# A change to a kernel

A Trainium2 kernel in raw Bass. Each change is traced through the code before it is run; then its result is given, and at the end why.

## The kernel

This version passes the check below. Parts that the changes do not touch are left out, as marked.

~~~python
import concourse.bass as bass
from concourse import mybir
from contextlib import ExitStack
N, E = 500, 16500
D, DE0, DE1 = 256, 128, 64
H0, KH = 64, 32
HEADS, C = 8, 32
EPS = 1e-5
P = 128
NB, NP = 4, 125
A = 2
STEPS = -(-E // (P * A * 2))
GR = 2 * STEPS
CH = GR * A
# ... lines 15 to 20 left out
WIN = 6
# ... lines 22 to 31 left out
XW = KI * WIN
CS = CH * WIN
ROUNDS = -(-N // WIN)
# ... lines 35 to 41 stand in the diff
F = mybir.dt.float32
FR = mybir.dt.float32r
I32 = mybir.dt.int32
ALU = mybir.AluOpType
ACT = mybir.ActivationFunctionType
AX = mybir.AxisListType.X
class Chain:
    def __init__(self, eng, sem):
        self.eng, self.sem, self.n = eng, sem, 0
# ... lines 51 to 54 left out
    def wait(self):
        self.eng.wait_ge(self.sem, self.n)
    def link(self, ins):
        self(ins)
# ... lines 59 to 82 stand in the diff
    ch.link(nc.vector.tensor_scalar(tmp, tmp, -0.5, 1.5, ALU.mult, ALU.add))
    ch.link(nc.vector.tensor_tensor(rs, rs, tmp, ALU.mult))
def build(nc, a, out):
    mtab = nc.dram_tensor("mtab", [N, 2 * H0], F, kind="Internal").ap()
    qtab = nc.dram_tensor("qtab", [N, D], F, kind="Internal").ap()
    ktab = nc.dram_tensor("ktab", [N + WIN1, 2 * D], F, kind="Internal").ap()
# ... lines 89 to 92 left out
    lo_i_d = nc.dram_tensor("lo_i_d", [CH], I32, kind="Internal").ap()
    lo_d = nc.dram_tensor("lo_d", [CH], F, kind="Internal").ap()
    span_d = nc.dram_tensor("span_d", [CH], F, kind="Internal").ap()
    node_d = nc.dram_tensor("node_d", [CS], F, kind="Internal").ap()
    ctx = ExitStack()
    with ctx:
        def sb(name, shape, dt=F, c=ctx):
            return c.enter_context(nc.sbuf_tensor(name, shape, dt))
# ... lines 101 to 105 left out
        s.ps = [psum[:, i, :] for i in range(8)]
        s.ident = sb("ident", [P, P])
        s.xres = sb("xres", [NP, NB, D])
# ... lines 109 to 114 left out
        s.lo_i = sb("lo_i", [1, CH], I32)
        s.start = sb("start", [1, CH], I32)
        s.node = sb("node", [PC, NPC])
        s.wn = sb("wn", [P, STEPS])
        s.wn0 = sb("wn0", [P, STEPS])
        s.iota_n = sb("iota_n", [P, N])
        s.iota_w = sb("iota_w", [P, WIN])
# ... lines 122 to 128 stand in the diff
        s.T0 = sb("T0", [KI, H0])
        stage_nodes0(nc, a, s, mtab, lo_d, lo_i_d, span_d, node_d, src_d, dst_d, ktab, vtab)
        stage_edges0(nc, a, s, mtab, eh_d)
        s.QT = sb("QT", [NP, NB, 2, D], FR)
# ... lines 133 to 145 left out
def stage_nodes0(nc, a, s, mtab, lo_d, lo_i_d, span_d, node_d, src_d, dst_d, ktab, vtab):
    with ExitStack() as ctx:
        def sb(name, shape, dt=F):
# ... lines 149 to 174 stand in the diff
        drf = sb("drf", [STEPS, C4, P])
        srf = sb("srf", [STEPS, C4, P])
        lo = sb("lo", [STEPS, C4])
        lo_i = sb("lo_ii", [STEPS, C4], I32)
        lox = sb("lox", [STEPS, C4, R1])
        hi = sb("hi", [STEPS, C4])
        span = sb("span", [STEPS, C4])
        nodes = sb("nodes", [STEPS, C4, WIN])
        lob = sb("lob", [P, CH])
        dst_i = sb("dst_i", [P, CH], I32)
        spans = sb("spans", [1, CH])
# ... lines 186 to 190 left out
        zero = sb("zero_rows", [WIN1, 2 * D])
        lox_ready = sem("lox_ready")
        wn_done = sem("wn_done")
# ... lines 194 to 199 stand in the diff
        edge_in = sem("edge_in")
# ... lines 201 to 238 stand in the diff
            act.dma_start(s.kw1[:, :], a["kw1"]).then_inc(edge_in, 16)
            act.dma_start(s.kb1[:, :], a["kb1"]).then_inc(edge_in, 16)
# ... lines 241 to 264 stand in the diff
            ch(nc.gpsimd.memset(s.ident[:, :], 0.0))
            ch(nc.gpsimd.iota(s.iota_n[:, :], pattern=[[1, N]], base=0, channel_multiplier=0, allow_small_or_imprecise_dtypes=True))
            ch(nc.gpsimd.iota(s.iota_w[:, :], pattern=[[1, WIN]], base=0, channel_multiplier=0, allow_small_or_imprecise_dtypes=True))
# ... lines 268 to 273 stand in the diff
        @block.vector
# ... lines 275 to 280 stand in the diff
            nc.vector.tensor_copy(srf[:, :, :], sr[:, :, :]).then_inc(rows_ready, 1)
            ch.wait()
            ch(nc.vector.tensor_reduce(lo[:, :], drf[:, :, :], AX, ALU.min))
            ch.link(nc.vector.tensor_reduce(hi[:, :], drf[:, :, :], AX, ALU.max))
            ch(nc.vector.tensor_copy(lo_i[:, :], lo[:, :]))
            ch(nc.vector.tensor_tensor(span[:, :], hi[:, :], lo[:, :], ALU.subtract))
# ... lines 287 to 324 stand in the diff
            ve.wait_ge(wn_done, 1)
            ch(nc.vector.tensor_scalar(s.wn[:, :], s.ps[3][:, 0:STEPS], slot[:, :], None, ALU.add))
            ch(nc.vector.tensor_scalar(s.wn0[:, :], s.ps[3][:, 0:STEPS], slot[:, :], None, ALU.add))
            ve.wait_ge(win_in, 64)
            ch(nc.vector.tensor_copy(s.start[:, :], s.lo_i[:, :]))
            ch(nc.vector.tensor_tensor(s.dl[:, :], s.dl[:, :], lob[:, :], ALU.subtract))
            ch.link(nc.vector.tensor_reduce(span1[:, :], spans[:, :], AX, ALU.max))
            for win, rounds in ((WIN, s.rounds), (WIN1, s.rounds1)):
                ch.link(nc.vector.tensor_scalar(over[:, :], s.iota_n[0:1, 0:ROUNDS], float(win), float(win), ALU.mult, ALU.add))
# ... lines 334 to 365 stand in the diff
            return ctx.enter_context(nc.sbuf_tensor(name, shape, dt))
        def sem(name):
            return ctx.enter_context(nc.semaphore(name))
# ... lines 369 to 379 left out
        X = each(sb, "X", [P, A, 2, KI, WIN], FR)
# ... lines 381 to 403 left out
        ut_kept = sem("ut_kept")
        u_done = sem("u_done")
        u_kept = sem("u_kept")
# ... lines 407 to 412 stand in the diff
        FREE = BUF0
        LOADS = sum(SEGMENTS[1:])
        YW = XW + WIN
        def rounds(eng):
# ... lines 417 to 422 stand in the diff
            def store(r, t, u):
                g = t * BUF0 + u
                sp.wait_ge(eh_ready, r * GR + g + (FREE + 1))
                sp.dma_start(eh_d[:, ds(g, 1), :].rearrange("p g e -> p (g e)"), eh[u][:, :].bitcast(F)).then_inc(eh_out[u], 16)
            with sp.Fori(0, rounds(sp)) as r:
# ... lines 428 to 438 left out
                    store(r, STEPS0 - 1, u)
                for u in range(BUF0):
                    sp.wait_ge(eh_out[u], (r + 1) * (16 * STEPS0))
# ... lines 442 to 447 stand in the diff
                        g = t * BUF0 + u
                        pl.wait_ge(idx_ready, r * GR + g + 1)
                        for c in range(A):
                            pl.wait_ge(bt_done, (r * GR + g) * A + c + 1)
                            pl.sem_inc(waited, 1)
                            pl.indirect_dma_start(mg[u][:, c, :].bitcast(F), None, mtab, bass.IndirectOffsetOnAxis(idx[u][:, c:c + 1], 0))\
                              .then_inc(mg_in[u][c], 16)
        @block.tensor
        def _(pe):
# ... lines 457 to 460 left out
            def hidden(r, t, u):
# ... lines 462 to 464 left out
                nc.tensor.matmul(s.ps[3 + u][0:KH, 0:GE], s.kw1[:, :], ea[u][:, 0, :], start=True, stop=True).then_inc(hidT_done, 1)
# ... lines 466 to 489 left out
            def columns(v):
                return slice(SEG_START[v] * STEP_COLS, SEG_START[v + 1] * STEP_COLS)
# ... lines 492 to 546 left out
        def _(act):
# ... lines 548 to 554 left out
            def prepare(r, t, u):
# ... lines 556 to 558 left out
                nc.scalar.activation(hidT[u][:, :], s.ps[3 + u][0:KH, 0:GE], ACT.Relu, bias=s.kb1[:, :]).then_inc(hidT_kept, 1)
# ... lines 560 to 562 left out
                nc.scalar.activation(hi[u][DE1:P, :].bitcast(FR), ea[u][DE1:P, 1, :], ACT.Copy).then_inc(hi_ready, 1)
            def keep(r, t, u):
# ... lines 565 to 569 left out
                nc.scalar.activation(CT[:, ds(at, A * WIN)].rearrange("p (c w) -> p c w", c=A),
                                     s.ps[u][0:KI, 0:A * YW].rearrange("p (c y) -> p c y", c=A)[:, :, XW:YW], ACT.Copy).then_inc(bt_kept, 1)
# ... lines 572 to 577 left out
            def keep_UT(r, v):
                act.wait_ge(ut_done, r * SEGS + (v + 1))
                nc.scalar.activation(UT[:, SEG_START[v] * STEP_COLS:SEG_START[v + 1] * STEP_COLS], s.ps[6][0:H0, 0:SEGMENTS[v] * STEP_COLS],
                                     ACT.Copy).then_inc(ut_kept, 1)
# ... lines 582 to 586 left out
            with act.Fori(0, rounds(act)) as r:
# ... lines 588 to 607 left out
                nc.scalar.activation(U[:, 0, :, :].rearrange("p a j -> p (a j)"), s.ps[7][0:PC, 0:NPC * H0], ACT.Copy).then_inc(u_kept, 1)
# ... lines 609 to 611 left out
        def _(ve):
            ve.sem_inc(eh_ready, FREE)
            ve.sem_inc(wh_ready, FREE)
            with ve.Fori(0, rounds(ve)) as r:
                with ve.Fori(0, STEPS0) as t:
                    for u in range(BUF0):
# ... lines 618 to 624 left out
                        nc.vector.tensor_tensor(wh[u][:, :, 0:KH], s.ps[3 + u][:, GE:GE + A * KH].rearrange("p (a i) -> p a i", a=A),
                                                s.w[:, ds(g * A, A)].unsqueeze(2).to_broadcast([P, A, KH]), ALU.mult).then_inc(wh_ready, 1)
                        ve.wait_ge(wh_ready, n + (FREE + 1))
                        nc.vector.tensor_copy(wp[u][:, 0, :, :].bitcast(FR), wh[u][:, :, :]).then_inc(wp_ready, 1)
                        ve.wait_ge(hi_ready, n + 1)
                        nc.vector.tensor_tensor(eh[u][DE1:P, :], ea[u][DE1:P, 1, :], hi[u][DE1:P, :], ALU.subtract).then_inc(eh_ready, 1)
                        ve.wait_ge(wp_ready, n * 2 + 1)
                        nc.vector.tensor_tensor(wp[u][:, 1, :, :].bitcast(FR), wh[u][:, :, :], wp[u][:, 0, :, :], ALU.subtract).then_inc(wp_ready, 1)
                        ve.wait_ge(wp_ready, n * 2 + 2)
                        for c in range(A):
                            nc.vector.tensor_tensor(X[u][:, c, :, :, :], wp[u][:, :, c, :].unsqueeze(3).to_broadcast([P, 2, KI, WIN]),
                                                    mask[u][:, c, :].unsqueeze(1).unsqueeze(1).to_broadcast([P, 2, KI, WIN]),
                                                    ALU.mult).then_inc(x_ready, 1)
# ... lines 638 to 641 left out
                nc.vector.tensor_tensor(U[:, 1, :, :].rearrange("p a j -> p (a j)"), s.ps[7][0:PC, 0:NPC * H0],
                                        U[:, 0, :, :].rearrange("p a j -> p (a j)").bitcast(F), ALU.subtract).then_inc(u_kept, 1)
# ... lines 644 to 647 left out
                nc.vector.tensor_tensor(s.updT[:, :], s.ps[6][0:H0, 0:N], s.updT[:, :], ALU.add).then_inc(round_done, 1)
                ve.wait_ge(round_done, r + 1)
def stage_nodes1(nc, a, s, qtab, ktab, src_d, dst_d):
    with ExitStack() as ctx:
        def sb(name, shape, dt=F):
# ... lines 653 to 665 stand in the diff
        kf = sb("kf", [NP, NB, D])
        hi_ready = sem("k_hi_ready")
        sum_ready = sem("k_sum_ready")
        q_ready = sem("q_ready")
        updR = sb("updR", [H0, N])
        w_in = sem("w_in")
        vec_in = sem("vec1_in")
        upd_ready = sem("upd_ready")
        out0_done = sem("out0_done")
        h_ready = sem("h1_ready")
        hT_done = sem("h1T_done")
        hT_ready = sem("h1T_ready")
        qkv_done = sem("qkv_done")
        k_ready = sem("k_ready")
        We = sb("We", [P, D])
# ... lines 681 to 690 stand in the diff
            sp.dma_start(vec[:, :, :].rearrange("p a d -> p (a d)"), a["vecs1"].to_broadcast([NP, len(VECS1) * D])).then_inc(vec_in, 16)
            for i, n in enumerate(("Wk", "Wq", "Wv")):
                sp.dma_start(W[:, :, i, :], a[n].rearrange("(k p) j -> p k j", p=P)).then_inc(w_in, 16)
# ... lines 694 to 696 left out
            for c in range(2 * A):
                sp.dma_start(s.dstb[c * R1:(c + 1) * R1, :, :], chunks[c:c + 1, :, :].to_broadcast([R1, STEPS, P])).then_inc(rows_in, 16)
            sp.dma_start(s.srcb[:, :, :], src_d.rearrange("(t c e) -> c t e", c=2 * A, e=P)[2 * A - 1:2 * A, :, :].to_broadcast([NP, STEPS, P])).then_inc(rows_in, 16)
            sp.wait_ge(rows_in, 16 * (2 * A + 1))
            sp.wait_ge(k_ready, 1)
            sp.dma_start(ktab[0:N, :].rearrange("(b p) d -> p b d", p=NP), s.kparts[:, :, :, :].rearrange("p b h d -> p b (h d)")).then_inc(s.k_out, 16)
            sp.wait_ge(q_ready, 1)
# ... lines 704 to 715 stand in the diff
            act.activation(s.vf[:, :, :].rearrange("p (a b) d -> p a (b d)", a=2), s.psum[0:NP, 0:2, :], ACT.Copy)
        @block.tensor
        def _(pe):
            pe.wait_ge(upd_ready, 1)
            for b in range(NB):
                last = nc.tensor.matmul(s.ps[b // 2][0:NP, (b % 2) * D:(b % 2 + 1) * D], updR[:, b * NP:(b + 1) * NP], s.w2s[:, :],
                                        start=True, stop=True)
            last.then_inc(out0_done, 1)
# ... lines 724 to 730 stand in the diff
            for i in range(3):
# ... lines 732 to 738 stand in the diff
        def _(ve):
            ch = Chain(ve, dve)
            nv = {n: vec[:, i, :] for i, n in enumerate(VECS1)}
            ve.wait_ge(vec_in, 16)
            ch.link(nc.vector.tensor_tensor(kb[:, :], nv["bk"], nv["be"], ALU.add))
            ve.wait_ge(out0_done, 1)
            for b in range(2):
# ... lines 746 to 752 stand in the diff
            nc.vector.tensor_copy(s.Wp[:, 0, :], We[:, :]).then_inc(wh_ready, 1)
            nc.vector.memset(s.alpha[:, :, :], 0.0)
            ve.wait_ge(wh_ready, 1)
            nc.vector.tensor_tensor(s.Wp[:, 1, :], We[:, :], s.Wp[:, 0, :].bitcast(F), ALU.subtract)
            def with_bias(i, bias, to, ready):
                ve.wait_ge(qkv_done, i + 1)
                nc.vector.tensor_tensor(to.rearrange("p (a b) d -> p a b d", a=2), s.psum[0:NP, (4, 6)[i]:(6, 8)[i], :].rearrange("p a (b d) -> p a b d", b=2),
                                        bias.unsqueeze(1).unsqueeze(1).to_broadcast([NP, 2, 2, D]), ALU.add).then_inc(ready, 1)
            with_bias(0, kb[:, :], kf[:, :, :], sum_ready)
            ve.wait_ge(hi_ready, 1)
            nc.vector.tensor_tensor(s.kparts[:, :, 1, :].bitcast(FR), kf[:, :, :], s.kparts[:, :, 0, :], ALU.subtract).then_inc(k_ready, 1)
# ... lines 764 to 767 left out
def stage_scores(nc, a, s, qtab, ktab, vtab, eh_d):
    with ExitStack() as ctx:
        def sb(name, shape, dt=F):
            return ctx.enter_context(nc.sbuf_tensor(name, shape, dt))
        def sem(name):
# ... lines 773 to 779 stand in the diff
        mt = each(sb, "mt", PAIRS, [P, P], FR)
        vb = sb("vb", [NP, NB, D])
        vparts = sb("vparts", [NP, NB, 2, D])
        ohT = each(sb, "ohT", PE_PAIRS, [NP, NB, P], FR)
# ... lines 784 to 790 left out
        v_out = sem("v_out")
# ... lines 792 to 811 left out
        def window(eng, t, u, c, ready=None):
            first = eng.value_load(s.start[0:1, ds((t * BUF1 + u) * A + c, 1)], min_val=0, max_val=N)
            if ready is not None:
                eng.wait_ge(key_done, ready)
# ... lines 816 to 819 left out
        def _(sp):
            sp.wait_ge(s.k_out, 16)
            with sp.Fori(0, rounds(sp)) as r:
                with sp.Fori(0, STEPS1) as t:
                    for v in range(PAIRS):
                        g = t * BUF1 + 2 * v
                        sp.wait_ge(key_done, past(r * GR + g + 1, BUF1))
                        sp.dma_start(eh[v][:, :, :].bitcast(F), eh_d[:, ds(g, 2), :]).then_inc(eh_in[v], 16)
# ... lines 828 to 831 left out
        def _(pl):
            nc.gpsimd.tensor_tensor(vb[:, :, :], s.vf[:, :, :], s.bv[:, :].unsqueeze(1).to_broadcast([NP, NB, D]), ALU.add).then_inc(vb_ready, 1)
            pl.wait_ge(s.q_out, 16)
            with pl.Fori(0, rounds(pl)) as r:
                with pl.Fori(0, STEPS1) as t:
                    for u in range(BUF1):
                        g = t * BUF1 + u
                        pl.wait_ge(pr_ready, past(r * GR + g, BUF1))
                        pl.wait_ge(idx_ready, r * GR + g + 1)
                        pl.sem_inc(waited, 1)
# ... lines 842 to 845 left out
            pl.wait_ge(v_hi_ready, 1)
            nc.gpsimd.tensor_tensor(vparts[:, :, 1, :].bitcast(FR), vb[:, :, :], vparts[:, :, 0, :], ALU.subtract).then_inc(v_ready, 1)
            pl.wait_ge(v_ready, 1)
            pl.dma_start(vtab[0:N, :].rearrange("(b p) d -> p b d", p=NP), vparts[:, :, :, :].rearrange("p b h d -> p b (h d)")).then_inc(v_out, 16)
            pl.wait_ge(v_out, 16)
        @block.scalar
        def _(act):
# ... lines 853 to 859 left out
            def keep_queries(r, t, u):
                g = t * BUF1 + u
                act.wait_ge(q_done, (r * STEPS1 + t) * PE_PAIRS + (u // 2 + PE_PAIRS + 1))
                act.wait_ge(pr_ready, past(r * GR + g, BUF1))
                nc.scalar.activation(qg[u][:, A - 1, :], s.ps[6 + u // 2][:, 0:D], ACT.Copy).then_inc(q_kept, 1)
# ... lines 865 to 871 left out
            act.sem_inc(q_kept, PE_PAIRS)
            act.wait_ge(vb_ready, 1)
            act.activation(vparts[:, :, 0, :].bitcast(FR), vb[:, :, :], ACT.Copy).then_inc(v_hi_ready, 1)
# ... lines 875 to 886 left out
        def _(pe):
            pe.sem_inc(key_done, FREE)
            pe.sem_inc(q_done, PE_PAIRS)
# ... lines 890 to 919 left out
        def _(ve):
# ... lines 921 to 927 left out
            def one_hot(r, t, v):
                ve.wait_ge(q_done, (r * STEPS1 + t) * PE_PAIRS + v + 1)
                nc.vector.tensor_tensor(ohT[v][:, :, :], s.srcb[:, ds(t * PAIRS + v, 1), :].to_broadcast([NP, NB, P]),
                                        s.nodeid[:, :].unsqueeze(2).to_broadcast([NP, NB, P]), ALU.is_equal).then_inc(oh_ready, 1)
            def scores(r, t, u):
                g = t * BUF1 + u
                if (u, A - 1) in PE_Q:
                    ve.wait_ge(qg_in[u], (r * STEPS1 + t) * (16 * (A - 1)) + 16 * (A - 1))
                    ve.wait_ge(q_kept, (r * STEPS1 + t) * PE_PAIRS + (u // 2 + PE_PAIRS + 1))
# ... lines 937 to 940 left out
                nc.vector.tensor_tensor(pr[u % 2][:, :, :], s.psum[:, u % BANKS * A:(u % BANKS + 1) * A, 0:D], qg[u][:, :, :], ALU.mult).then_inc(pr_ready, 1)
            def add(r, t, u):
                g = t * BUF1 + u
                ve.wait_ge(pr_ready, past(r * GR + g, 0))
                nc.vector.tensor_reduce(part_sum[:, ds(g * A, A), :].rearrange("p a h -> p (a h)"),
                                        pr[u % 2][:, :, :].rearrange("p a (h c) -> p (a h) c", c=C), AX, ALU.add).then_inc(alpha_done, 1)
# ... lines 947 to 970 left out
def stage_values(nc, a, s, vtab, out):
    with ExitStack() as ctx:
        def sb(name, shape, dt=F):
            return ctx.enter_context(nc.sbuf_tensor(name, shape, dt))
        def sem(name):
            return ctx.enter_context(nc.semaphore(name))
# ... lines 977 to 1048 left out
        def _(pl):
            part = s.alpha[:, first_pad:, :]
            nc.gpsimd.affine_select(out=part, in_=part, compare_op=ALU.is_ge, fill=-3.0e38, base=E - 1 - first_pad * P,
                                    pattern=[[-P, CH - first_pad], [0, HEADS]], channel_multiplier=-1).then_inc(masked, 1)
            pl.wait_ge(pm_ready, 1)
            nc.gpsimd.partition_all_reduce(am[:, :], pm[:, :], P, bass.bass_isa.ReduceOp.max).then_inc(am_ready, 1)
            pl.sem_inc(pl_ready, FREE)
            with pl.Fori(0, rounds(pl)) as r:
                with pl.Fori(0, STEPS1) as t:
                    for u in range(BUF1):
                        n = r * GR + t * BUF1 + u
                        b = u % BANKS
                        pl.wait_ge(ph_ready, past(n, 0))
                        pl.wait_ge(sum_done, past(n, BANKS))
                        nc.gpsimd.tensor_tensor(pl_[b][:, :, :], pv[b][:, :, :], ph[b][:, :, :].bitcast(F), ALU.subtract).then_inc(pl_ready, 1)
            pl.wait_ge(sm_ready, 1)
            nc.gpsimd.partition_all_reduce(pm[:, :], sm[:, :], P, bass.bass_isa.ReduceOp.add).then_inc(total_ready, 1)
        @block.scalar
        def _(act):
            act.sem_inc(ph_ready, FREE)
            act.wait_ge(shifted, 1)
            act.activation(s.alpha[:, :, :], s.alpha[:, :, :], ACT.Exp, scale=float(C) ** -0.5).then_inc(exp_done, 1)
            AHEAD = BUF1 - 2
            def step(r, t, last=False):
                for u in range(BUF1):
# ... lines 1074 to 1081 left out
                    nc.scalar.activation(ph[b][:, :, :], pv[b][:, :, :], ACT.Copy).then_inc(ph_ready, 1)
# ... lines 1083 to 1093 left out
            for h in range(2):
                act.activation(outT[:, h, :], s.ps[6 + h][:, 0:N], ACT.Copy).then_inc(outT_kept, 1)
        @block.tensor
        def _(pe):
# ... lines 1098 to 1111 left out
            def add(r, t, u):
                n = r * GR + t * BUF1 + u
                pe.wait_ge(oh_ready, n + 1)
                for part, ready in ((ph, ph_ready), (pl_, pl_ready)):
                    pe.wait_ge(ready, past(n, 0))
# ... lines 1117 to 1141 left out
        def _(ve):
            ve.sem_inc(pv_ready, FREE)
            nc.vector.tensor_copy(s.wn[:, :], s.wn0[:, :]).then_inc(restored_wn, 1)
            nc.vector.tensor_copy(s.start[:, :], s.lo_i[:, :]).then_inc(restored, 1)
            nc.vector.memset(zero[:, :].bitcast(F), 0.0).then_inc(zero_ready, 1)
# ... lines 1147 to 1150 left out
            def weigh(r, t, u):
# ... lines 1152 to 1155 left out
                nc.vector.tensor_tensor(pv[b][:, :, :].rearrange("p a (h c) -> p a h c", c=C),
                                        s.psum[:, b * A:(b + 1) * A, 0:D].rearrange("p a (h c) -> p a h c", c=C),
                                        s.alpha[:, ds(g * A, A), :].unsqueeze(3).to_broadcast([P, A, HEADS, C]),
                                        ALU.mult).then_inc(pv_ready, 1)
# ... lines 1160 to 1177 left out
            nc.vector.tensor_reduce(pm[:, :], by_head, AX, ALU.max).then_inc(pm_ready, 1)
            ve.wait_ge(am_ready, 1)
            nc.vector.tensor_tensor(s.alpha[:, :, :], s.alpha[:, :, :], am[:, :].unsqueeze(1).to_broadcast([P, CH, HEADS]),
                                    ALU.subtract).then_inc(shifted, 1)
            ve.wait_ge(exp_done, 1)
            with ve.Fori(0, rounds(ve)) as r:
# ... lines 1184 to 1186 left out
                nc.vector.tensor_scalar(s.wn[:, :], s.wn[:, :], float(WIN1), None, ALU.add).then_inc(wn_ready, 1)
                nc.vector.tensor_scalar(s.start[:, :], s.start[:, :], float(WIN1), float(N), ALU.add, ALU.min).then_inc(round_done, 1)
# ... lines 1189 to 1192 left out
            nc.vector.tensor_reduce(sm[:, :], by_head, AX, ALU.add).then_inc(sm_ready, 1)
# ... lines 1194 to 1197 left out
            nc.vector.tensor_tensor(scaled[:, :, :].rearrange("p b (h c) -> p b h c", c=C),
                                    s.psum[0:NP, 0:NB, 0:D].rearrange("p b (h c) -> p b h c", c=C),
                                    rsum[0:NP, :].unsqueeze(1).unsqueeze(3).to_broadcast([NP, NB, HEADS, C]), ALU.mult).then_inc(scaled_ready, 1)
            ve.wait_ge(scaled_ready, 1)
            nc.vector.tensor_tensor(res[:, :, :], scaled[:, :, :], s.xres[:, :, :], ALU.add).then_inc(res_ready, 1)
def kernel(**inputs):
# ... lines 1204 to 1206 left out
    x = {k: np.ascontiguousarray(v) for k, v in inputs.items()}
    l0 = {k[7:]: v for k, v in x.items() if k.startswith("L0_gnn_")}
    l1 = {k[7:]: v for k, v in x.items() if k.startswith("L1_gnn_")}
    def padded(v, fill):
# ... lines 1211 to 1216 stand in the diff
    rows = np.concatenate([kw2, kb2])
    ea128 = padded(x["edge_attr_128"].T, 0).reshape(P, GR, GE)
    ea64 = padded(x["edge_attr_64"].T, 0).reshape(DE1, GR, GE)
    arrays = {
# ... lines 1221 to 1223 left out
        "src_rows": src.reshape(STEPS, 2 * A, P),
        "dst_rows": dst.reshape(STEPS, 2 * A, P),
        "w_pc": per_chunk(padded(x["edge_weight"], 0)),
# ... lines 1227 to 1234 stand in the diff
        "Wq": l1["Wq"], "Wk": l1["Wk"], "Wv": l1["Wv"], "We": l1["We"],
    }
    nc = bacc.Bacc("TRN2", target_bir_lowering=False, num_devices=1)
    aps = {n: nc.dram_tensor(f"in_{n}", v.shape, mybir.dt.from_np(v.dtype), kind="ExternalInput").ap() for n, v in arrays.items()}
    out = nc.dram_tensor("out", [N, D], F, kind="ExternalOutput").ap()
# ... lines 1240 to 1242 left out
~~~

## The check

Each version is built for the chip and then run in the instruction-level simulator with its race detector on. The run must end, and the outputs must be finite and agree with the reference within bounds. A version can fail by a data race, a semaphore race, a deadlock, NaN or inf, wrong values, a read of memory that it has not written, or a refusal by the build. The simulator fills memory that was never written with NaN and refuses most reads of bytes that still belong to an earlier tile.

## Change 1, to the kernel above

~~~diff
--- before.py
+++ after.py
@@ -35,7 +35,8 @@
 STEP_COLS = BUF0 * A * WIN
 PC = 99
 NPC = CS // PC
-VECS0 = ["g_in", "be_in", "m_in", "v_in", "g_out", "be_out", "m_out", "v_out", "b2"]
+VECS0 = ["g_out", "be_out", "m_out", "v_out", "b2"]
+NORMS = 4
 VECS1 = ["bq", "bk", "bv", "be", "bias"]
 assert N == NB * NP and max(SEGMENTS) * STEP_COLS <= 512 and CS % PC == 0 and BUF0 * STEPS0 == GR and A * (XW + WIN) <= 512
 assert all((n - 1) * ips < KI for n, ips in zip(SEGMENTS, IPS))
@@ -59,24 +60,21 @@
         self.wait()
 def ds(start, size):
     return bass.ds(start, size)
-def normalised(nc, eng, ch, sqrt_in, sqrt_done, tiles, xin, hout, n, ready=None):
-    mean, var, rs, tmp, sq = tiles
-    ch.link(nc.vector.tensor_reduce(mean[:, :], xin[:, :, :], AX, ALU.add))
-    ch.link(nc.vector.tensor_scalar(mean[:, :], mean[:, :], 1.0 / D, None, ALU.mult))
-    ch.link(nc.vector.tensor_tensor(hout[:, :, :], xin[:, :, :], mean[:, :].unsqueeze(2).to_broadcast([NP, NB, D]), ALU.subtract))
-    ch.link(nc.vector.tensor_tensor(sq[:, :, :], hout[:, :, :], hout[:, :, :], ALU.mult))
-    ch.link(nc.vector.tensor_reduce(var[:, :], sq[:, :, :], AX, ALU.add))
-    nc.vector.tensor_scalar(var[:, :], var[:, :], 1.0 / D, EPS, ALU.mult, ALU.add).then_inc(sqrt_in, 1)
+def layer_norm(nc, eng, ch, sqrt_in, sqrt_done, n, tiles, xin, hout):
+    stats, mv, v, rs, tmp = tiles
+    for b in range(NB):
+        ch(nc.vector.bn_stats(stats[:, b, :], xin[:, b, :]))
+    ch.wait()
+    for b in range(NB):
+        ch(nc.vector.bn_aggr(mv[:, b, :], stats[:, b, :]))
+    ch.wait()
+    nc.vector.tensor_scalar(v[:, :], mv[:, :, 1], EPS, None, ALU.add).then_inc(sqrt_in, 1)
     eng.wait_ge(sqrt_done, n)
-    rsqrt_refined(nc, ch, rs[:, :], var[:, :], tmp[:, :])
-    ch.link(nc.vector.tensor_tensor(hout[:, :, :], hout[:, :, :], rs[:, :].unsqueeze(2).to_broadcast([NP, NB, D]), ALU.mult))
-    last = nc.vector.tensor_scalar(hout[:, :, :], hout[:, :, :], 0.0, None, ALU.max)
-    if ready is None:
-        ch.link(last)
-    else:
-        last.then_inc(ready, 1)
-def rsqrt_refined(nc, ch, rs, v, tmp):
-    ch.wait()
+    rsqrt(nc, ch, rs[:, :], v[:, :], tmp[:, :])
+    for b in range(NB):
+        last = nc.vector.tensor_scalar(hout[:, b, :], xin[:, b, :], mv[:, b, 0:1], rs[:, b:b + 1], ALU.subtract, ALU.mult)
+    return last
+def rsqrt(nc, ch, rs, v, tmp):
     ch.link(nc.vector.reciprocal(rs, rs))
     ch.link(nc.vector.tensor_tensor(tmp, rs, rs, ALU.mult))
     ch.link(nc.vector.tensor_tensor(tmp, tmp, v, ALU.mult))
@@ -122,7 +120,9 @@
         s.nodeid = sb("nodeid", [NP, NB])
         s.updT = sb("updT", [H0, N])
         s.w2s = sb("w2s", [H0, D])
-        s.upd_ab = sb("upd_ab", [H0, 2])
+        s.scale = sb("scale", [P, NORMS])
+        s.shift = sb("shift", [P, NORMS])
+        s.Mt = sb("Mt", [NP, NB, 2 * H0], FR)
         s.kb1 = sb("kb1", [KH, 1])
         s.kw1 = sb("kw1", [P, KH])
         s.T = sb("T", [P, KI, H0])
@@ -149,26 +149,20 @@
             return ctx.enter_context(nc.sbuf_tensor(name, shape, dt))
         def sem(name):
             return ctx.enter_context(nc.semaphore(name))
-        s.mean = sb("mean0", [NP, NB])
-        s.var = sb("var0", [NP, NB])
-        s.rs = sb("rs0", [NP, NB])
-        s.tmp4 = sb("tmp40", [NP, NB])
-        s.h = sb("h0", [NP, NB, D])
-        s.sq = sb("sq0", [NP, NB, D])
-        s.hT = sb("hT0", [P, 2, NB, NP])
+        tiles = (sb("stats0", [NP, NB, 6]), sb("mv0", [NP, NB, 2]), sb("var0", [NP, NB]), sb("rs0", [NP, NB]), sb("tmp0", [NP, NB]))
+        h = sb("h0", [NP, NB, D])
+        hT = sb("hT0", [P, 2, NB * NP])
         vec = sb("vec0", [NP, len(VECS0), D])
-        small = sb("small", [NP, 5, H0])
-        vr = sb("vr", [NP, 2 * D + H0])
-        vv = sb("vv", [NP, 2 * D + H0])
-        vt = sb("vt", [NP, 2 * D + H0])
-        cin = sb("cin", [NP, D])
-        cmsg = sb("cmsg", [NP, H0])
+        cols = sb("cols", [P, 4 * NORMS + 1])
+        cv = sb("cv", [P, NORMS])
+        crs = sb("crs", [P, NORMS])
+        ctmp = sb("ctmp", [P, NORMS])
+        vr = sb("vr", [NP, D])
+        vv = sb("vv", [NP, D])
+        vt = sb("vt", [NP, D])
+        cout = sb("cout", [NP, D])
         w1 = sb("w1", [P, 2, H0])
-        ones1 = sb("ones1", [1, P])
-        up = sb("up", [H0, 4])
-        upt = sb("upt", [H0, 4])
-        Mf = sb("Mf", [NP, NB, H0])
-        Mt = sb("Mt", [NP, NB, 2 * H0], FR)
+        MT = sb("MT", [H0, NB * NP])
         C4 = 2 * A
         dr = sb("dr", [STEPS, C4, P], I32)
         sr = sb("sr", [STEPS, C4, P], I32)
@@ -194,6 +188,8 @@
         rows_ready = sem("rows_ready")
         rows_out = sem("rows_out")
         x_in = sem("x_in")
+        cols_in = sem("cols_in")
+        cols_ready = sem("cols_ready")
         vec_in = sem("vec_in")
         dst_in = sem("dst_in")
         weights_in = sem("weights_in")
@@ -201,38 +197,44 @@
         win_out = sem("win_out")
         win_in = sem("win_in")
         win_ready = sem("win_ready")
-        m_out = sem("m_out")
-        m_ready = sem("m_ready")
         dve = sem("dve_done")
         pool = sem("pool_done")
-        sqrt_in = sem("sqrt_in")
-        sqrt_done = sem("sqrt_done")
         h_ready = sem("h_ready")
         hT_done = sem("hT_done")
         hT_ready = sem("hT_ready")
         mm_done = sem("mm_done")
+        MT_ready = sem("MT_ready")
+        M_done = sem("M_done")
+        sqrt_in = sem("sqrt_in")
+        sqrt_done = sem("sqrt_done")
         block = ctx.enter_context(nc.Block())
         @block.sync
         def _(sp):
-            sp.dma_start(s.h[:, :, :], a["x"].rearrange("(b p) d -> p b d", p=NP)).then_inc(x_in, 16)
-            sp.dma_start(vec[:, :, :].rearrange("p a d -> p (a d)"), a["vecs0"].to_broadcast([NP, len(VECS0) * D])).then_inc(vec_in, 16)
-            sp.dma_start(small[:, :, :].rearrange("p a d -> p (a d)"), a["msg_vecs"].to_broadcast([NP, 5 * H0])).then_inc(vec_in, 16)
-            sp.dma_start(up[:, :], a["upd_vecs"]).then_inc(vec_in, 16)
+            sp.dma_start(s.xres[:, :, :], a["x"].rearrange("(b p) d -> p b d", p=NP)).then_inc(x_in, 16)
             sp.dma_start(w1[:, :, :], a["w1"].rearrange("(k p) j -> p k j", p=P)).then_inc(weights_in, 16)
             sp.dma_start(s.w2s[:, :], a["w2"]).then_inc(weights_in, 16)
+            sp.dma_start(vec[:, :, :].rearrange("p a d -> p (a d)"), a["vecs0"].to_broadcast([NP, len(VECS0) * D])).then_inc(vec_in, 16)
             sp.dma_start(s.w[:, :], a["w_pc"]).then_inc(edge_in, 16)
+            sp.wait_ge(win_ready, 1)
+            sp.dma_start(lo_d.rearrange("(g a) -> g a", a=C4), lo[:, :]).then_inc(win_out, 16)
+            sp.dma_start(lo_i_d.rearrange("(g a) -> g a", a=C4), lo_i[:, :]).then_inc(win_out, 16)
+            sp.dma_start(span_d.rearrange("(g a) -> g a", a=C4), span[:, :]).then_inc(win_out, 16)
+            sp.dma_start(node_d.rearrange("(g a) -> g a", a=C4 * WIN), nodes[:, :, :].rearrange("g a w -> g (a w)")).then_inc(win_out, 16)
+            sp.wait_ge(win_out, 64)
+            sp.dma_start(lob[:, :], lo_d.rearrange("(o c) -> o c", o=1).to_broadcast([P, CH])).then_inc(win_in, 16)
+            sp.dma_start(s.lo_i[:, :], lo_i_d.rearrange("(o c) -> o c", o=1)).then_inc(win_in, 16)
+            sp.dma_start(spans[:, :], span_d.rearrange("(o c) -> o c", o=1)).then_inc(win_in, 16)
+            sp.dma_start(s.node[:, :], node_d.rearrange("(q j) -> q j", j=NPC)).then_inc(win_in, 16)
             sp.wait_ge(rows_ready, 1)
             sp.dma_start(dst_d.rearrange("(g a) -> g a", a=C4 * P), drf[:, :, :].rearrange("g a e -> g (a e)")).then_inc(rows_out, 16)
             sp.dma_start(src_d.rearrange("(g a) -> g a", a=C4 * P), srf[:, :, :].rearrange("g a e -> g (a e)")).then_inc(rows_out, 16)
             sp.dma_start(ktab[N:, :], zero[:, :]).then_inc(rows_out, 16)
             sp.dma_start(vtab[N:, :], zero[:, :]).then_inc(rows_out, 16)
             sp.wait_ge(rows_out, 64)
-            sp.wait_ge(m_ready, 1)
-            sp.dma_start(mtab.rearrange("(b p) d -> p b d", p=NP), Mt[:, :, :].bitcast(F)).then_inc(m_out, 16)
-            sp.wait_ge(m_out, 16)
         @block.scalar
         def _(act):
             act.dma_start(dr[:, :, :], a["dst_rows"]).then_inc(dst_in, 16)
+            act.dma_start(cols[:, :], a["cols"]).then_inc(cols_in, 16)
             act.dma_start(sr[:, :, :], a["src_rows"]).then_inc(dst_in, 16)
             act.dma_start(s.src_i[:, :], a["src_pc"]).then_inc(edge_in, 16)
             act.dma_start(dst_i[:, :], a["dst_pc"]).then_inc(edge_in, 16)
@@ -241,24 +243,17 @@
             act.dma_start(s.T[0:H0, :, :], a["T"]).then_inc(edge_in, 16)
             act.dma_start(s.T[H0:P, :, :], a["T"]).then_inc(edge_in, 16)
             act.dma_start(s.T0[:, :], a["T0"]).then_inc(edge_in, 16)
-            act.wait_ge(win_ready, 1)
-            act.dma_start(lo_d.rearrange("(g a) -> g a", a=C4), lo[:, :]).then_inc(win_out, 16)
-            act.dma_start(lo_i_d.rearrange("(g a) -> g a", a=C4), lo_i[:, :]).then_inc(win_out, 16)
-            act.dma_start(span_d.rearrange("(g a) -> g a", a=C4), span[:, :]).then_inc(win_out, 16)
-            act.dma_start(node_d.rearrange("(g a) -> g a", a=C4 * WIN), nodes[:, :, :].rearrange("g a w -> g (a w)")).then_inc(win_out, 16)
-            act.wait_ge(win_out, 64)
-            act.dma_start(lob[:, :], lo_d.rearrange("(o c) -> o c", o=1).to_broadcast([P, CH])).then_inc(win_in, 16)
-            act.dma_start(s.lo_i[:, :], lo_i_d.rearrange("(o c) -> o c", o=1)).then_inc(win_in, 16)
-            act.dma_start(spans[:, :], span_d.rearrange("(o c) -> o c", o=1)).then_inc(win_in, 16)
-            act.dma_start(s.node[:, :], node_d.rearrange("(q j) -> q j", j=NPC)).then_inc(win_in, 16)
-            act.wait_ge(sqrt_in, 1)
+            for n, (to, of) in enumerate(((crs, cv), (tiles[3], tiles[2]))):
+                act.wait_ge(sqrt_in, n + 1)
+                act.activation(to[:, :], of[:, :], ACT.Sqrt).then_inc(sqrt_done, 1)
+            act.wait_ge(cols_ready, 1)
+            for k in range(2):
+                act.wait_ge(hT_done, k + 1)
+                act.activation(hT[:, k, :], s.ps[k][:, 0:N], ACT.Relu, bias=s.shift[:, k:k + 1], scale=s.scale[:, k:k + 1]).then_inc(hT_ready, 1)
+            act.wait_ge(mm_done, 1)
+            act.activation(MT[:, :], s.ps[2][0:H0, 0:N], ACT.Relu, bias=s.shift[0:H0, 2:3], scale=s.scale[0:H0, 2:3]).then_inc(MT_ready, 1)
+            act.wait_ge(sqrt_in, 3)
             act.activation(vr[:, :], vv[:, :], ACT.Sqrt).then_inc(sqrt_done, 1)
-            act.activation(upt[:, 0:1], upt[:, 1:2], ACT.Sqrt).then_inc(sqrt_done, 1)
-            act.wait_ge(sqrt_in, 2)
-            act.activation(s.rs[:, :], s.var[:, :], ACT.Sqrt).then_inc(sqrt_done, 1)
-            act.wait_ge(hT_done, 2)
-            for k in range(2):
-                act.activation(s.hT[:, k, :, :].rearrange("p b n -> p (b n)"), s.ps[k][:, 0:N], ACT.Copy).then_inc(hT_ready, 1)
         @block.gpsimd
         def _(pl):
             ch = Chain(pl, pool)
@@ -268,6 +263,7 @@
             ch(nc.gpsimd.iota(s.nodeid[:, :], pattern=[[NP, NB]], base=0, channel_multiplier=1, allow_small_or_imprecise_dtypes=True))
             ch(nc.gpsimd.iota(slot_i[:, :], pattern=[[0, 1]], base=0, channel_multiplier=1))
             ch(nc.gpsimd.memset(zero[:, :], 0.0))
+            nc.gpsimd.memset(s.updT[:, :], 0.0)
             ch.wait()
             ch(nc.gpsimd.affine_select(out=s.ident[:, :], in_=s.ident[:, :], compare_op=ALU.not_equal, fill=1.0,
                                        base=0, pattern=[[-1, P]], channel_multiplier=1))
@@ -275,6 +271,7 @@
         def _(ve):
             ch = Chain(ve, dve)
             nv = {n: vec[:, i, :] for i, n in enumerate(VECS0)}
+            g, be, m, v = (cols[:, i * NORMS:(i + 1) * NORMS] for i in range(4))
             ve.wait_ge(dst_in, 32)
             ve.wait_ge(pool, 6)
             ch(nc.vector.tensor_copy(drf[:, :, :], dr[:, :, :]))
@@ -287,38 +284,23 @@
             nc.vector.tensor_tensor(nodes[:, :, :], lo[:, :].unsqueeze(2).to_broadcast([STEPS, C4, WIN]),
                                     s.iota_w[0:STEPS, :].unsqueeze(1).to_broadcast([STEPS, C4, WIN]), ALU.add).then_inc(win_ready, 1)
             nc.vector.tensor_copy(lox[:, :, :], lo[:, :].unsqueeze(2).to_broadcast([STEPS, C4, R1])).then_inc(lox_ready, 1)
+            ve.wait_ge(cols_in, 16)
+            ch(nc.vector.tensor_tensor(m[:, 2:3], m[:, 2:3], cols[:, 4 * NORMS:], ALU.subtract))
+            nc.vector.tensor_scalar(cv[:, :], v, EPS, None, ALU.add).then_inc(sqrt_in, 1)
+            ve.wait_ge(sqrt_done, 1)
+            ch.wait()
+            rsqrt(nc, ch, crs[:, :], cv[:, :], ctmp[:, :])
+            ch.link(nc.vector.tensor_tensor(s.scale[:, :], g, crs[:, :], ALU.mult))
+            ch.link(nc.vector.tensor_tensor(ctmp[:, :], m, s.scale[:, :], ALU.mult))
+            nc.vector.tensor_tensor(s.shift[:, :], be, ctmp[:, :], ALU.subtract).then_inc(cols_ready, 1)
+            ve.wait_ge(x_in, 16)
+            ch.link(layer_norm(nc, ve, ch, sqrt_in, sqrt_done, 2, tiles, s.xres, h))
+            for k in range(2):
+                nc.vector.tensor_scalar(h[:, :, k * P:(k + 1) * P], h[:, :, k * P:(k + 1) * P], 0.0, None, ALU.max).then_inc(h_ready, 1)
+            ve.wait_ge(vec_in, 16)
+            nc.vector.tensor_scalar(vv[:, :], nv["v_out"], EPS, None, ALU.add).then_inc(sqrt_in, 1)
             ch.link(nc.vector.tensor_scalar(slot_i[:, :], slot_i[:, :], R1 - 1, 1, ALU.bitwise_and, ALU.logical_shift_right))
             ch(nc.vector.tensor_copy(slot[:, :], slot_i[:, :]))
-            ve.wait_ge(vec_in, 48)
-            ch(nc.vector.tensor_scalar(vv[:, 0:D], nv["v_in"], EPS, None, ALU.add))
-            ch(nc.vector.tensor_scalar(vv[:, D:2 * D], nv["v_out"], EPS, None, ALU.add))
-            ch(nc.vector.tensor_scalar(vv[:, 2 * D:], small[:, 3, :], EPS, None, ALU.add))
-            nc.vector.tensor_scalar(upt[:, 1:2], up[:, 3:4], EPS, None, ALU.add).then_inc(sqrt_in, 1)
-            ve.wait_ge(x_in, 16)
-            ch.link(nc.vector.tensor_copy(s.xres[:, :, :], s.h[:, :, :]))
-            normalised(nc, ve, ch, sqrt_in, sqrt_done, (s.mean, s.var, s.rs, s.tmp4, s.sq), s.xres, s.h, 3)
-            rsqrt_refined(nc, ch, vr[:, :], vv[:, :], vt[:, :])
-            rsqrt_refined(nc, ch, upt[:, 0:1], upt[:, 1:2], upt[:, 2:3])
-            ch.link(nc.vector.tensor_tensor(vr[:, 0:D], vr[:, 0:D], nv["g_in"], ALU.mult))
-            ch.link(nc.vector.tensor_tensor(cin[:, :], nv["m_in"], vr[:, 0:D], ALU.mult))
-            ch.link(nc.vector.tensor_tensor(cin[:, :], nv["be_in"], cin[:, :], ALU.subtract))
-            ch.link(nc.vector.tensor_tensor(s.h[:, :, :], s.h[:, :, :], vr[:, 0:D].unsqueeze(1).to_broadcast([NP, NB, D]), ALU.mult))
-            ch.link(nc.vector.tensor_tensor(s.h[:, :, :], s.h[:, :, :], cin[:, :].unsqueeze(1).to_broadcast([NP, NB, D]), ALU.add))
-            nc.vector.tensor_scalar(s.h[:, :, :], s.h[:, :, :], 0.0, None, ALU.max).then_inc(h_ready, 1)
-            ch.link(nc.vector.tensor_tensor(vr[:, 2 * D:], vr[:, 2 * D:], small[:, 0, :], ALU.mult))
-            ch.link(nc.vector.tensor_tensor(cmsg[:, :], small[:, 4, :], small[:, 2, :], ALU.subtract))
-            ch.link(nc.vector.tensor_tensor(cmsg[:, :], cmsg[:, :], vr[:, 2 * D:], ALU.mult))
-            ch.link(nc.vector.tensor_tensor(cmsg[:, :], cmsg[:, :], small[:, 1, :], ALU.add))
-            ve.wait_ge(weights_in, 32)
-            ch.link(nc.vector.tensor_tensor(vr[:, D:2 * D], vr[:, D:2 * D], nv["g_out"], ALU.mult))
-            ch(nc.vector.tensor_tensor(s.w2s[:, :], s.w2s[:, :], vr[0:H0, D:2 * D], ALU.mult))
-            ch.link(nc.vector.tensor_tensor(cin[:, :], nv["b2"], nv["m_out"], ALU.subtract))
-            ch.link(nc.vector.tensor_tensor(cin[:, :], cin[:, :], vr[:, D:2 * D], ALU.mult))
-            ch.link(nc.vector.tensor_tensor(cin[:, :], cin[:, :], nv["be_out"], ALU.add))
-            ch(nc.vector.tensor_tensor(s.xres[:, :, :], s.xres[:, :, :], cin[:, :].unsqueeze(1).to_broadcast([NP, NB, D]), ALU.add))
-            ch.link(nc.vector.tensor_tensor(s.upd_ab[:, 0:1], upt[:, 0:1], up[:, 0:1], ALU.mult))
-            ch.link(nc.vector.tensor_tensor(upt[:, 3:4], up[:, 2:3], s.upd_ab[:, 0:1], ALU.mult))
-            ch(nc.vector.tensor_tensor(s.upd_ab[:, 1:2], up[:, 1:2], upt[:, 3:4], ALU.subtract))
             ve.wait_ge(edge_in, 16 * 8)
             ch(nc.vector.tensor_copy(s.src_f[:, :], s.src_i[:, :]))
             ch.link(nc.vector.tensor_copy(s.dl[:, :], dst_i[:, :]))
@@ -334,32 +316,38 @@
                 ch.link(nc.vector.tensor_scalar(over[:, :], over[:, :], span1[:, :], None, ALU.is_le))
                 ch.link(nc.vector.tensor_reduce(count[:, :], over[:, :], AX, ALU.add))
                 ch.link(nc.vector.tensor_copy(rounds[:, :], count[:, :]))
-            ch(nc.vector.memset(s.updT[:, :], 0.0))
-            ve.wait_ge(mm_done, 1)
-            ch.link(nc.vector.tensor_tensor(Mf[:, :, :], s.ps[2][0:NP, 0:NB * H0].rearrange("p (b j) -> p b j", j=H0),
-                                            vr[:, 2 * D:].unsqueeze(1).to_broadcast([NP, NB, H0]), ALU.mult))
-            ch.link(nc.vector.tensor_tensor(Mf[:, :, :], Mf[:, :, :],
-                                            cmsg[:, :].unsqueeze(1).to_broadcast([NP, NB, H0]), ALU.add))
-            ch.link(nc.vector.tensor_scalar(Mf[:, :, :], Mf[:, :, :], 0.0, None, ALU.max))
-            ch.link(nc.vector.tensor_copy(Mt[:, :, 0:H0], Mf[:, :, :]))
-            nc.vector.tensor_tensor(Mt[:, :, H0:], Mf[:, :, :], Mt[:, :, 0:H0].bitcast(F), ALU.subtract).then_inc(m_ready, 1)
+            ve.wait_ge(M_done, 1)
+            M = s.ps[4][0:NP, 0:NB * H0].rearrange("p (b j) -> p b j", j=H0)
+            ch.link(nc.vector.tensor_copy(s.Mt[:, :, 0:H0], M))
+            nc.vector.tensor_tensor(s.Mt[:, :, H0:], M, s.Mt[:, :, 0:H0].bitcast(F), ALU.subtract)
+            ve.wait_ge(sqrt_done, 3)
+            rsqrt(nc, ch, vr[:, :], vv[:, :], vt[:, :])
+            ve.wait_ge(weights_in, 32)
+            ch.link(nc.vector.tensor_tensor(vr[:, :], vr[:, :], nv["g_out"], ALU.mult))
+            ch(nc.vector.tensor_tensor(s.w2s[:, :], s.w2s[:, :], vr[0:H0, :], ALU.mult))
+            ch.link(nc.vector.tensor_tensor(cout[:, :], nv["b2"], nv["m_out"], ALU.subtract))
+            ch.link(nc.vector.tensor_tensor(cout[:, :], cout[:, :], vr[:, :], ALU.mult))
+            ch.link(nc.vector.tensor_tensor(cout[:, :], cout[:, :], nv["be_out"], ALU.add))
+            ch(nc.vector.tensor_tensor(s.xres[:, :, :], s.xres[:, :, :], cout[:, :].unsqueeze(1).to_broadcast([NP, NB, D]), ALU.add))
         @block.tensor
         def _(pe):
             pe.wait_ge(pool, 7)
             pe.wait_ge(lox_ready, 1)
             nc.tensor.transpose(s.ps[3][:, 0:STEPS], lox[:, :, :].rearrange("g a r -> g (a r)"), s.ident[0:STEPS, 0:STEPS]).then_inc(wn_done, 1)
-            pe.wait_ge(h_ready, 1)
             for k in range(2):
+                pe.wait_ge(h_ready, k + 1)
                 for b in range(NB):
-                    last = nc.tensor.transpose(s.ps[k][:, b * NP:(b + 1) * NP], s.h[:, b, k * P:(k + 1) * P], s.ident[0:NP, 0:NP])
+                    last = nc.tensor.transpose(s.ps[k][:, b * NP:(b + 1) * NP], h[:, b, k * P:(k + 1) * P], s.ident[0:NP, 0:NP])
                 last.then_inc(hT_done, 1)
             pe.wait_ge(weights_in, 32)
-            pe.wait_ge(hT_ready, 2)
+            for k in range(2):
+                pe.wait_ge(hT_ready, k + 1)
+                last = nc.tensor.matmul(s.ps[2][0:H0, 0:N], w1[:, k, :], hT[:, k, :], start=(k == 0), stop=(k == 1))
+            last.then_inc(mm_done, 1)
+            pe.wait_ge(MT_ready, 1)
             for b in range(NB):
-                for k in range(2):
-                    last = nc.tensor.matmul(s.ps[2][0:NP, b * H0:(b + 1) * H0], s.hT[:, k, b, :], w1[:, k, :],
-                                            start=(k == 0), stop=(k == 1))
-            last.then_inc(mm_done, 1)
+                last = nc.tensor.transpose(s.ps[4][0:NP, b * H0:(b + 1) * H0], MT[:, b * NP:(b + 1) * NP], s.ident[0:H0, 0:H0])
+            last.then_inc(M_done, 1)
 def stage_edges0(nc, a, s, mtab, eh_d):
     with ExitStack() as ctx:
         def sb(name, shape, dt=F):
@@ -407,6 +395,7 @@
         sel_ready = sem("sel_ready")
         upd_done = sem("upd_done")
         round_done = sem("round_done")
+        m_out = sem("m_out")
         waited = sem("waited0")
         waited_act = sem("waited0_act")
         block = ctx.enter_context(nc.Block())
@@ -417,6 +406,7 @@
             return eng.value_load(s.rounds[0:1, 0:1], min_val=0, max_val=ROUNDS - 1) + 1
         @block.sync
         def _(sp):
+            sp.dma_start(mtab.rearrange("(b p) d -> p b d", p=NP), s.Mt[:, :, :].bitcast(F)).then_inc(m_out, 16)
             def load(t, u):
                 g = t * BUF0 + u
                 sp.dma_start(ea[u][:, :, :].rearrange("p a e -> p (a e)"), a["ea"][:, ds(g * (2 * GE), 2 * GE)]).then_inc(ea_in[u], 16)
@@ -442,6 +432,7 @@
                 sp.wait_ge(round_done, r + 1)
         @block.gpsimd
         def _(pl):
+            pl.wait_ge(m_out, 16)
             with pl.Fori(0, rounds(pl)) as r:
                 with pl.Fori(0, STEPS0) as t:
                     for u in range(BUF0):
@@ -653,13 +644,9 @@
             return ctx.enter_context(nc.sbuf_tensor(name, shape, dt))
         def sem(name):
             return ctx.enter_context(nc.semaphore(name))
-        s.mean = sb("mean1", [NP, NB])
-        s.var = sb("var1", [NP, NB])
-        s.rs = sb("rs1", [NP, NB])
-        s.tmp4 = sb("tmp41", [NP, NB])
-        s.h = sb("h1", [NP, NB, D])
-        s.sq = sb("sq1", [NP, NB, D])
-        s.hT = sb("hT1", [P, 2, NB, NP])
+        tiles = (sb("stats1", [NP, NB, 6]), sb("mv1", [NP, NB, 2]), sb("var1", [NP, NB]), sb("rs1", [NP, NB]), sb("tmp1", [NP, NB]))
+        h = sb("h1", [NP, NB, D])
+        hT = sb("hT1", [P, 2, NB, NP])
         vec = sb("vec1", [NP, len(VECS1), D])
         W = sb("Wqkv", [P, 2, 3, D])
         kb = sb("kb", [NP, D])
@@ -681,10 +668,9 @@
         we_in = sem("we_in")
         wh_ready = sem("we_hi_ready")
         rows_in = sem("rows1_in")
-        aggr = sem("aggr1_done")
-        dve = sem("dve_done1")
         sqrt_in = sem("sqrt1_in")
         sqrt_done = sem("sqrt1_done")
+        dve = sem("dve_done1")
         block = ctx.enter_context(nc.Block())
         @block.sync
         def _(sp):
@@ -704,12 +690,12 @@
             sp.dma_start(qtab.rearrange("(b p) d -> p b d", p=NP), s.qf[:, :, :]).then_inc(s.q_out, 16)
         @block.scalar
         def _(act):
-            act.activation(updR[:, :], s.updT[:, :], ACT.Relu, bias=s.upd_ab[:, 1:2], scale=s.upd_ab[:, 0:1]).then_inc(upd_ready, 1)
+            act.activation(updR[:, :], s.updT[:, :], ACT.Relu, bias=s.shift[0:H0, 3:4], scale=s.scale[0:H0, 3:4]).then_inc(upd_ready, 1)
             act.wait_ge(sqrt_in, 1)
-            act.activation(s.rs[:, :], s.var[:, :], ACT.Sqrt).then_inc(sqrt_done, 1)
-            act.wait_ge(hT_done, 2)
+            act.activation(tiles[3][:, :], tiles[2][:, :], ACT.Sqrt).then_inc(sqrt_done, 1)
             for k in range(2):
-                act.activation(s.hT[:, k, :, :].rearrange("p b n -> p (b n)"), s.ps[2 + k][:, 0:N], ACT.Copy).then_inc(hT_ready, 1)
+                act.wait_ge(hT_done, k + 1)
+                act.activation(hT[:, k, :, :].rearrange("p b n -> p (b n)"), s.ps[2 + k][:, 0:N], ACT.Relu).then_inc(hT_ready, 1)
             act.wait_ge(sum_ready, 1)
             act.activation(s.kparts[:, :, 0, :].bitcast(FR), kf[:, :, :], ACT.Copy).then_inc(hi_ready, 1)
             act.wait_ge(qkv_done, 3)
@@ -724,7 +710,7 @@
             pe.wait_ge(h_ready, 1)
             for k in range(2):
                 for b in range(NB):
-                    last = nc.tensor.transpose(s.ps[2 + k][:, b * NP:(b + 1) * NP], s.h[:, b, k * P:(k + 1) * P], s.ident[0:NP, 0:NP])
+                    last = nc.tensor.transpose(s.ps[2 + k][:, b * NP:(b + 1) * NP], h[:, b, k * P:(k + 1) * P], s.ident[0:NP, 0:NP])
                 last.then_inc(hT_done, 1)
             pe.wait_ge(hT_ready, 2)
             pe.wait_ge(w_in, 48)
@@ -732,7 +718,7 @@
                 for b in range(NB):
                     bank = s.ps[(4, 6, 0)[i] + b // 2]
                     for k in range(2):
-                        last = nc.tensor.matmul(bank[0:NP, (b % 2) * D:(b % 2 + 1) * D], s.hT[:, k, b, :], W[:, k, i, :],
+                        last = nc.tensor.matmul(bank[0:NP, (b % 2) * D:(b % 2 + 1) * D], hT[:, k, b, :], W[:, k, i, :],
                                                 start=(k == 0), stop=(k == 1))
                 last.then_inc(qkv_done, 1)
         @block.vector
@@ -746,7 +732,7 @@
                 ch(nc.vector.tensor_tensor(s.xres[:, 2 * b:2 * b + 2, :], s.ps[b][0:NP, :].rearrange("p (b d) -> p b d", b=2),
                                            s.xres[:, 2 * b:2 * b + 2, :], ALU.add))
             ch.wait()
-            normalised(nc, ve, ch, sqrt_in, sqrt_done, (s.mean, s.var, s.rs, s.tmp4, s.sq), s.xres, s.h, 1, h_ready)
+            layer_norm(nc, ve, ch, sqrt_in, sqrt_done, 1, tiles, s.xres, h).then_inc(h_ready, 1)
             ch.link(nc.vector.tensor_tensor(s.xres[:, :, :], s.xres[:, :, :], nv["bias"].unsqueeze(1).to_broadcast([NP, NB, D]), ALU.add))
             nc.vector.tensor_copy(s.bv[:, :], nv["bv"])
             ve.wait_ge(we_in, 32)
@@ -773,7 +759,7 @@
             return ctx.enter_context(nc.semaphore(name))
         def each(f, name, n, *args):
             return [f(f"{name}{u}", *args) for u in range(n)]
-        PE_PAIRS = 2
+        PE_PAIRS = 1
         PE_Q = [(2 * v + 1, A - 1) for v in range(PE_PAIRS)]
         eh = each(sb, "eh1", PAIRS, [P, 2, GE], FR)
         kw = each(sb, "kwin", PAIRS, [P, D], FR)
@@ -1211,6 +1197,10 @@
         return np.pad(v, [(0, 0)] * (v.ndim - 1) + [(0, EP - E)], constant_values=fill)
     def per_chunk(v):
         return np.ascontiguousarray(v.reshape(CH, P).T)
+    def tall(v):
+        return np.pad(v, (0, P - len(v)))
+    def columns(k):
+        return [l0[f"{k}_in"][:P], l0[f"{k}_in"][P:], tall(l0[f"{k}_msg"]), tall(l0[f"{k}_upd"])]
     src, dst = padded(x["src"], 0), padded(x["dst"], N - 1)
     kw2 = l0["kw2"].reshape(KH, H0 + 1, H0)
     kb2 = l0["kb2"].reshape(1, H0 + 1, H0)
@@ -1227,8 +1217,7 @@
         "ea": np.ascontiguousarray(np.stack([ea128, np.concatenate([ea64, ea64])], axis=2)).reshape(P, 2 * EP),
         "vecs0": np.concatenate([l0[n] for n in VECS0]).reshape(1, -1),
         "vecs1": np.concatenate([l1[n] for n in VECS1]).reshape(1, -1),
-        "msg_vecs": np.concatenate([l0[n] for n in ("g_msg", "be_msg", "m_msg", "v_msg", "b1")]).reshape(1, -1),
-        "upd_vecs": np.ascontiguousarray(np.stack([l0[n] for n in ("g_upd", "be_upd", "m_upd", "v_upd")], axis=1)),
+        "cols": np.ascontiguousarray(np.stack([c for k in ("g", "be", "m", "v") for c in columns(k)] + [tall(l0["b1"])], axis=1)),
         "w1": l0["w1"], "w2": l0["w2"], "kw1": l0["kw1"], "kb1": l0["kb1"].reshape(KH, 1),
         "T": np.ascontiguousarray(rows[:, 1:, :].transpose(2, 0, 1)),
         "T0": np.ascontiguousarray(rows[:, 0, :]),
~~~

### Trace

1. Hunks in order.
- VECS0 shrinks to five vectors; `NORMS = 4` is new.
- `normalised` becomes `layer_norm` on `bn_stats`/`bn_aggr`; `rsqrt` loses its leading `ch.wait()`.
- `s.upd_ab` gives way to `s.scale`, `s.shift` and a persistent `s.Mt`.
- stage_nodes0: new tiles, `cols`, `MT`; semaphores `cols_in`, `cols_ready`, `MT_ready`, `M_done`; window DMAs move from ACT to SP; banks 0, 1, 2, 4; `updT` memset moves to Pool.
- stage_edges0: the `mtab` store and `m_out` arrive.
- stage_nodes1: local `h`/`hT`, ReLU moved to ACT, `shift`/`scale` column 3.
- stage_scores: `PE_PAIRS` 2 to 1.
- Host: `cols` replaces `msg_vecs` and `upd_vecs`.

2. Does `rsqrt` without `ch.wait()` read something unfinished? In `layer_norm`, `v` is written by the instruction carrying `.then_inc(sqrt_in, 1)`. ACT waits for that, writes `rs`, and raises `sqrt_done`. DVE waits `sqrt_done >= n` before `reciprocal(rs, rs)`. Both `rs` and `v` are thus complete. The `cv` and `vv` calls have the same handshake.

3. `layer_norm` by hand, b = 0..3: `bn_stats` reads [125, 256] and writes six values; `ch.wait()` covers all four; `bn_aggr` writes mean and variance; `ch.wait()` again. `mv[:, :, 1]` is [125, 4], matching `v`. The final op uses `mv[:, b, 0:1]` and `rs[:, b:b + 1]`, two fp32 per-partition scalars. The Trainium skill requires two pointer scalars to share a dtype, and these do. (x − mean)·rs equals the old result before its ReLU.

4. Only the fourth normalising op has an increment. Could the ReLU in stage_nodes0 or PE in stage_nodes1 read blocks 0..2 early? The Trainium skill describes the VectorE queue as strict FIFO, with a next op not starting until the pipe empties. The fourth op's completion therefore follows the first three. `ch.link(layer_norm(...))` and `.then_inc(h_ready, 1)` both hang on that fourth op.

5. In stage_nodes1, the op after `layer_norm` writes `s.xres` in place with `bias`, while the normalising ops read `s.xres`, with no wait between. Is that an overwrite hazard? The old code had linked its last read of `xres`. Now only DVE order separates them. The skill's stale-read warning concerns reading after a write; here the earlier instruction reads and the later one writes after the earlier has streamed its input. On one in-order engine that cannot corrupt. How the race detector treats it is not printed, so a small risk stays.

6. stage_nodes0 `sqrt` counts. DVE raises `sqrt_in` at `cv` (1), `layer_norm` (2), `vv` (3). ACT's loop waits 1 then 2, later 3; `sqrt_done` reaches 1, 2, 3. DVE waits 1, 2, 3 in matching places. Does ACT's position make a cycle? Between 2 and 3 ACT waits `cols_ready` (raised by DVE before `layer_norm`), `hT_done` 1 and 2, and `mm_done`. PE raises those after `h_ready` 1 and 2, which DVE gives before its `M_done` wait. PE then needs `MT_ready` from ACT, which comes before ACT's third sqrt. DVE waits `M_done` first, then `sqrt_done` 3. The order is acyclic.

7. The moved window DMAs: SP waits `win_ready`, stores four (`win_out` 64), loads four (`win_in` 64), then waits `rows_ready`. DVE raises `rows_ready` and `win_ready` before it waits `win_in`. All of SP's input loads, including `s.w`, precede these waits. `edge_in` needs 128: one from SP and seven on ACT, of which kw1, kb1, T twice and T0 are printed along with `src_i` and `dst_i`. It reaches 128.

8. The algebra of `cols`: 4 groups of 4 plus `b1`, so [128, 17]. `m[:, 2:3]` becomes m_msg − b1. That write is only `ch(...)`; is it complete before `ctmp = m * scale`? `ch.wait()` and the links inside `rsqrt` cover it. shift = be − (m − b1)·scale, so relu(scale·x + shift) is the norm with b1 folded in. Columns 0 and 1 cover channels 0–127 and 128–255, column 2 msg, column 3 upd. Padding rows have v = 0, so sqrt(EPS), finite, and only `[0:H0]` is read. `cols_ready` is on the last op, after `scale` was linked.

9. PE path. Each k writes four 125-column blocks to bank k, 500 of 512 columns; ACT reads bank k after `hT_done >= k + 1`, while PE may write the other bank. Then bank 2 gets [64, 500], k = 0 with `start=True`, k = 1 accumulating, each after its `hT_ready`. ACT reads it after `mm_done`. Four transposes [64,125] to [125,64] fill bank 4, 256 columns. DVE reads bank 4 after `M_done`. The subtract has one PSUM input, `M`, and one SBUF input, within the one-PSUM-tensor rule. The first `Mt` half is linked before it is re-read. DVE reads bank 3 for `wn` after `wn_done`, and PE does not return to bank 3 in this stage.

10. DVE reordering: `slot_i` and `slot` are now computed after `vv`; `slot` is only `ch(...)`, and the later `ch.link(... s.dl ...)` waits past it before `s.wn`. `vec_in` has one DMA and one wait of 16. `vr` and `cout` are linked before the `w2s` and `xres` writes that read them.

11. `s.Mt`'s second half and the Pool memset of `updT` have no increment. Who orders them with the next block? The printed `act.activation(s.vf...)` ends ACT's stage_nodes1 stream with no increment, and Pool reads `s.vf` first in stage_scores with no wait; the close of a block must order that. The memset does not use `ch`, so pool counts stay 6 and 7, matching `wait_ge(pool, 6)` and `(pool, 7)`.

12. `mtab` is stored at the start of stage_edges0 and Pool does `pl.wait_ge(m_out, 16)` before any gather. That is the full increment of one DMA, the count the Trainium skill ties to landed data. `mtab`'s only printed reader is Pool.

13. `PE_PAIRS = 1`. PE_Q = [(1, 1)]. `q_done` starts at 1; `one_hot` waits for 1 at t = 0, v = 0; `keep_queries` for u = 1 waits 0 + 0 + 1 + 1 = 2. At t = 1 these become 2 and 3, one increment per trip. `q_kept` starts at 1 and `scores` waits 2 at t = 0. The printed counts scale. The gathers on Pool and the loops calling these are left out; step u = 3 must now gather both chunks there. `srcb` indexing uses `PAIRS`, unaffected.

14. Space: `s.Mt` adds 4·128·4 = 2048 bytes per partition to later stages, `scale` and `shift` 32, less 8. stage_scores gives back 4·128·4 = 2048 from one `ohT`. stage_nodes1 loses the 4096-byte `sq`. Totals for stage_edges0, stage_scores and stage_values cannot be formed.

15. Weighing: no certain fault appears. Remaining risks are the detector's view of the `xres` overwrite, unseen `PE_PAIRS` lines, and space. The riskiest new access is the gather from `mtab`, closed by `pl.wait_ge(m_out, 16)`. The forecast is a pass.

Verdict before the run: it passes the check (chance of passing: 76 in 100).

### Result

The version failed with a data race.

~~~text
RaceCondition: Single-core race (core 0)
WRITE(xres) without proper synchronization with prior op READ(xres) which is DVE instruction #627, but this WRITE is only synchronized with DVE instructions through #626.
Prior Instruction I-2623 : DVE TensorScalarPtr wait:S[dve_done1]>=16 out=[dt.float32@h1_set:[[1024, 125], [1, 256]]] in=[dt.float32@xres_set:[[1024, 125], [1, 256]], dt.float32@mv1_set:[[8, 125], [1, 1]], dt.float32@rs1_set:[[4, 125], [1, 1]]] op0=AluOpType.subtract reverse0=False op1=AluOpType.mult reverse1=False apply_transpose=False is_tensor_scalar_addr=False is_scalar_tensor_tensor=False is_tensor_tensor_scan=False negate_second_output=False 
Current Instruction I-2627 : DVE TensorTensor out=[dt.float32@xres_set:[[1024, 125], [1, 1024]]] in=[dt.float32@xres_set:[[1024, 125], [1, 1024]], dt.float32@vec1_set+1024:[[1280, 125], [0, 4], [1, 256]]] op=AluOpType.add  update:S[dve_done1]++1
~~~

## Trying a fix

Step 5 names this overwrite. I-2623, DVE #627, is block 0's normalising read of `xres`; I-2627 is the `bias` write, synchronized only through #626. It needs completion of all four reads, which `h_ready` on the fourth supplies; stage_nodes0 already links its `layer_norm`.

~~~diff
--- before.py
+++ after.py
@@ -734,4 +734,5 @@
             ch.wait()
             layer_norm(nc, ve, ch, sqrt_in, sqrt_done, 1, tiles, s.xres, h).then_inc(h_ready, 1)
+            ve.wait_ge(h_ready, 1)
             ch.link(nc.vector.tensor_tensor(s.xres[:, :, :], s.xres[:, :, :], nv["bias"].unsqueeze(1).to_broadcast([NP, NB, D]), ALU.add))
             nc.vector.tensor_copy(s.bv[:, :], nv["bv"])
~~~

`h_ready` reaches 1 when the fourth normalising operation completes, after the three before it, so the `bias` write follows every read of `xres`. The incrementing instruction precedes the wait on the same engine, so no cycle or new count arises, and no space is added. A second fault may still hide behind the first, most likely in the left-out lines that use `PE_PAIRS = 1` in stage_scores. A pass is the likelier result. Chance of passing: 86 in 100.

The patched version passed the check.

The run confirms that DVE's wait on `h_ready` orders the `bias` add after all four reads of `xres`, and that nothing else in the check fails; the patched version was not run on a chip. The patch cures the fault. The forecast's worry over left-out `PE_PAIRS` lines was a guess, and no fault showed there.

## Why change 1 failed

The deciding rule comes from the message: for this checker a VectorE write after a VectorE read of the same bytes needs a wait or an explicit drain that covers the read, and queue order alone does not count. In the passing kernel the last read of `xin`, the `mean` subtract, was under `ch.link`, and the ReLU worked on `hout` only.

The wait added is a real ordering. Harm on a chip was not run: the Trainium skill's VectorE page measures stale reads after a write, which is the other order.

The trace in hindsight. Step 5 went wrong. It found the exact place and saw that the old link on the last `xres` read was gone. It then closed with "On one in-order engine that cannot corrupt" and left the detector as "a small risk". The check runs that detector, so the detector's rule had to decide.

The printed code gave the warning: `Chain` waits on the same engine that issues its ops, and `normalised` put that around its read of `xin`. Stage_nodes0 wraps `layer_norm` in `ch.link`, while stage_nodes1 does not; step 4 noted both call forms without comparing what DVE itself waits for.

Step 4 also cited the pipe emptying without the page's qualification that a next op which is not held starts earlier. Its conclusion, that the fourth op's increment covers the earlier three, was accepted by the checker in the patched version. Step 15 then ranked the overwrite only among remaining risks.

To carry over. When a rewrite of a raw Bass helper moves its last read of a buffer to ops that carry no increment, or one that only other engines await, check that a wait or an explicit drain covers that read before the same engine overwrites the buffer; this checker does not accept VectorE queue order alone for it.
